# Vector-engine building of the Strassen-style operand sums and differences (S2 to S4, T2 to T4) in the weight-product phase, with its semaphore counts

A Trainium2 kernel in raw Bass, reviewed for correctness before it was run.

## The reference

~~~python
import numpy as np
import jax
import jax.numpy as jnp
def _softmax(x, axis=-1):
    return jax.nn.softmax(x, axis=axis)
def _gelu(x):
    return jax.nn.gelu(x, approximate=True)
def _silu(x):
    return jax.nn.silu(x)
def _sigmoid(x):
    return jax.nn.sigmoid(x)
def _layernorm(x, axis=-1, eps=1e-05):
    m = jnp.mean(x, axis=axis, keepdims=True)
    v = jnp.var(x, axis=axis, keepdims=True)
    return (x - m) / jnp.sqrt(v + eps)
def _scatter_add(tgt, idx, src, axis=0):
    return tgt.at[idx].add(src)
def _segment_sum(src, seg, n):
    return jax.ops.segment_sum(src, seg, n)
kernel_name = 'mk_adaln_ffn_d1_seqx_r4_418668'
def setup_inputs(seed: int=0):
    np.random.seed(seed)
    _w = jnp.asarray
    def _rec_inputs():
        import jax
        import jax.numpy as jnp
        _rk = jax.random.key(seed)
        x = -0.000125 + 0.9999 * jax.random.normal(jax.random.fold_in(_rk, 1), (32, 64, 1024), jnp.float32)
        _lenS = 64 - jax.random.randint(jax.random.fold_in(_rk, 7), (32,), 0, max(1, 64 // 4) + 1, jnp.int32)
        _lenS2 = 64 - jax.random.randint(jax.random.fold_in(_rk, 8), (32,), 0, max(1, 64 // 4) + 1, jnp.int32)
        itok_B_0_7 = jax.random.randint(jax.random.fold_in(_rk, 11), (32,), 0, 8, jnp.int32)
        return (x, itok_B_0_7)
    x, itok_B_0_7 = _rec_inputs()
    def _L0_cond_setup():
        import jax, jax.numpy as jnp
        import numpy as np
        TOP_K = 2
        LANG_BIAS = 5.0
        SCALING = 32.0 / 16.0
        LANGUAGE_PAD_ID = -1
        key = jax.random.key(seed)
        ks = jax.random.split(key, 6)
        B, T, D, O, E, R = (4, 512, 1024, 1024, 8, 16)
        x = jax.random.normal(ks[0], (B, T, D), dtype=jnp.float32)
        language_ids = jax.random.randint(ks[1], (B,), 0, E).astype(jnp.int64)
        W = jax.random.normal(ks[2], (O, D), dtype=jnp.float32) * (1.0 / np.sqrt(D))
        Wr = jax.random.normal(ks[3], (E, D), dtype=jnp.float32) * (1.0 / np.sqrt(D))
        A = jax.random.normal(ks[4], (E, R, D), dtype=jnp.float32) * (1.0 / np.sqrt(D))
        Bm = jax.random.normal(ks[5], (O, R), dtype=jnp.float32) * 0.0
        Bm = jnp.broadcast_to(Bm, (E, O, R)) + jax.random.normal(ks[5], (E, O, R), dtype=jnp.float32) * 0.02
        return {'x': x, 'language_ids': language_ids, 'W': W, 'Wr': Wr, 'A': A, 'B': Bm}
    _L0_cond_all = _L0_cond_setup()
    _L0_cond_in = {k: v for k, v in _L0_cond_all.items() if k in ('W', 'Wr', 'A', 'B')}
    del _L0_cond_all
    def _L0_ffn_setup():
        import jax, jax.numpy as jnp
        import numpy as np
        SCALE = 16.0 / 8.0
        key = jax.random.key(seed)
        ks = jax.random.split(key, 6)
        B, S, IN, OUT, E, R = (4, 512, 1024, 1024, 4, 8)
        x = jax.random.normal(ks[0], (B, S, IN), dtype=jnp.float32)
        W = jax.random.normal(ks[1], (OUT, IN), dtype=jnp.float32) * 0.02
        b = jax.random.normal(ks[2], (OUT,), dtype=jnp.float32) * 0.02
        A = jax.random.normal(ks[3], (E, R, IN), dtype=jnp.float32) * 0.02
        Bm = jax.random.normal(ks[4], (E, OUT, R), dtype=jnp.float32) * 0.02
        Wr = jax.random.normal(ks[5], (E, IN), dtype=jnp.float32) * 0.02
        return {'x': x, 'W': W, 'b': b, 'A': A, 'Bm': Bm, 'Wr': Wr}
    _L0_ffn_all = _L0_ffn_setup()
    _L0_ffn_in = {k: v for k, v in _L0_ffn_all.items() if k in ('W', 'b', 'A', 'Bm', 'Wr')}
    del _L0_ffn_all
    return {'x': x, 'itok_B_0_7': itok_B_0_7, 'L0_cond_W': _L0_cond_in['W'], 'L0_cond_Wr': _L0_cond_in['Wr'], 'L0_cond_A': _L0_cond_in['A'], 'L0_cond_B': _L0_cond_in['B'], 'L0_ffn_W': _L0_ffn_in['W'], 'L0_ffn_b': _L0_ffn_in['b'], 'L0_ffn_A': _L0_ffn_in['A'], 'L0_ffn_Bm': _L0_ffn_in['Bm'], 'L0_ffn_Wr': _L0_ffn_in['Wr']}
def reference(x, itok_B_0_7, L0_cond_W, L0_cond_Wr, L0_cond_A, L0_cond_B, L0_ffn_W, L0_ffn_b, L0_ffn_A, L0_ffn_Bm, L0_ffn_Wr):
    import jax
    import jax.numpy as jnp
    def _L0_cond_ref(x, language_ids, W, Wr, A, B):
        import jax, jax.numpy as jnp
        import numpy as np
        TOP_K = 2
        LANG_BIAS = 5.0
        SCALING = 32.0 / 16.0
        LANGUAGE_PAD_ID = -1
        base = jnp.einsum('btd,od->bto', x, W)
        E = Wr.shape[0]
        logits = jnp.einsum('btd,ed->bte', x.astype(jnp.float32), Wr.astype(jnp.float32))
        expert_targets = language_ids
        valid = expert_targets >= 0
        tgt = jnp.where(valid, expert_targets, 0)
        bias = jax.nn.one_hot(tgt, E, dtype=logits.dtype) * LANG_BIAS
        bias = jnp.where(valid[:, None], bias, 0.0)
        logits = logits + bias[:, None, :]
        topw, topi = jax.lax.top_k(logits, TOP_K)
        weights = jax.nn.softmax(topw, axis=-1)
        gates = jnp.sum(jax.nn.one_hot(topi, E, dtype=weights.dtype) * weights[..., None], axis=-2)
        gates = gates.astype(x.dtype)
        h = jnp.einsum('btd,erd->bter', x, A)
        lora_out = jnp.einsum('bter,bte,eor->bto', h, gates, B)
        return base + SCALING * lora_out
    def _L0_ffn_ref(x, W, b, A, Bm, Wr):
        import jax, jax.numpy as jnp
        import numpy as np
        SCALE = 16.0 / 8.0
        base_out = jnp.einsum('bsi,oi->bso', x, W) + b
        gates = jax.nn.softmax(jnp.einsum('bsi,ei->bse', x, Wr), axis=-1)
        proj_r = jnp.einsum('bsi,eri->bser', x, A)
        lora_out = jnp.einsum('bser,eor->bseo', proj_r, Bm)
        lora_mix = jnp.einsum('bse,bseo->bso', gates * SCALE, lora_out)
        return base_out + lora_mix
    x = x + _L0_ffn_ref(_L0_cond_ref(x, itok_B_0_7, L0_cond_W, L0_cond_Wr, L0_cond_A, L0_cond_B), L0_ffn_W, L0_ffn_b, L0_ffn_A, L0_ffn_Bm, L0_ffn_Wr)
    return x
_drawn_inputs = setup_inputs
def setup_inputs(seed=0):
    import zlib
    import numpy as np
    out = dict(_drawn_inputs(seed))
    spreads = {}
    factors = {'L0_cond_Wr': 6.978, 'L0_ffn_b': 3.315, 'L0_ffn_Wr': 3.433}
    for name, (base, spread) in spreads.items():
        noise = np.random.default_rng([zlib.crc32(name.encode()), seed]).standard_normal(out[name].shape)
        drawn = base * np.exp(spread * noise) if base else spread * noise
        out[name] = jnp.asarray(drawn.astype(out[name].dtype))
    for name, factor in factors.items():
        out[name] = (out[name] * factor).astype(out[name].dtype)
    return out
~~~

## The kernel before

This version passed the check below.

Parts that the change does not touch are left out, as marked.

~~~python
import concourse.bass as bass
from concourse import mybir
from contextlib import ExitStack
def adaln_ffn_kernel(nc, part_2, part_1, part_3, part_4, tokens, gate_proj, mix_rows, language, out):
    F32 = mybir.dt.float32
    F32R = mybir.dt.float32r
    I32 = mybir.dt.int32
    U32 = mybir.dt.uint32
    ALU = mybir.AluOpType
    ACT = mybir.ActivationFunctionType
    AX = mybir.AxisListType
    P = 128
    BANK = 512
    D = out.shape[1]
    KC = D // P
    HALF = KC // 2
    TILES = out.shape[0] // P
    PAIRS = TILES // 2
    E1 = 8
    ER1 = gate_proj.shape[2] - E1
    R1 = ER1 // E1
    E2 = 4
    MIX = mix_rows.shape[0]
# ... lines 24 to 26 left out
    LANG_BIAS = 5.0
    HB = part_4.shape[2]
    HZ = D // 2
    HSEC = HB - HZ
    ROWS_A = HALF * P
    MCOLS = 2 * HB
    WIDE = 354
    HTAIL = HB - WIDE
    ZT = HZ - WIDE
    GH = (ER1 + E1) // 2
    NARROW = GH + HTAIL
    GATE_AT = WIDE - GH
    SEC_AT = GH + ZT
    STORED = 3 * P
    CUT = (0, 2 * P, HB)
    WARM_UP = 7
    STEPS_F = 7 * HALF
    RING = 6
# ... lines 45 to 49 left out
    S_MADE = {S2: 2, S1: 2, S3: 3, S4: 4}
    S_NO_FIRST = {S2: 1, S1: 2, S3: 3, S4: 4}
    S_NO = {S2: 1, S3: 2, S1: 3, S4: 4}
    BANK_A, BANK_B, BANK_C, BANK_D, BANK_T, BANK_U, BANK_WARM = 3, 0, 1, 2, 4, 7, 7
    BANK_NA, BANK_NB, BANK_NC = 6, 7, 4
    FIRST_BANK = (0, 0, 1, 1)
    SECOND_BANK = (2, 3, 6, 7)
    RT_BANK = 4
    ctx = ExitStack()
    with ctx:
        def sb(name, shape, dt=F32):
            return ctx.enter_context(nc.sbuf_tensor(name, shape, dt))
        def sem(name):
            return ctx.enter_context(nc.semaphore(name))
# ... lines 64 to 68 left out
        with nc.sbuf_tensor("c_plain", [P, 4, HALF, HB], F32) as c_plain:
# ... lines 70 to 95 left out
        with nc.sbuf_tensor("bt_high", [P, KC, P], F32R) as bt_high, \
                nc.sbuf_tensor("bt_low", [P, KC, P], F32R) as bt_low:
            pass
        stage = sb("stage", [P, 2, D])
        IN_W = ROWS_A + P + HB
        with nc.sbuf_tensor("in_1", [P, HALF, IN_W], F32) as in_1, \
                nc.sbuf_tensor("in_2", [P, HALF, IN_W], F32) as in_2, \
                nc.sbuf_tensor("in_3", [P, HALF, 2 * ROWS_A + HB], F32) as in_3, \
                nc.sbuf_tensor("in_4", [P, HALF, HB], F32) as in_4, \
                nc.sbuf_tensor("a_sum", [P, HALF, ROWS_A], F32) as a_sum, \
                nc.sbuf_tensor("a_high", [P, RING, ROWS_A], F32R) as a_high, \
                nc.sbuf_tensor("a_low", [P, RING, ROWS_A], F32R) as a_low, \
                nc.sbuf_tensor("b_high", [P, RING, HB], F32R) as b_high, \
                nc.sbuf_tensor("b_low", [P, RING, HB], F32R) as b_low:
# ... lines 110 to 117 left out
        block_pair(B22, "c22", cw_high, cw_low)
        block_pair(T2, "t2", t_high, t_low)
        s_plain = sb("s_plain", [P, 4, HALF, P])
        block_pair(T1, "t1", t_high, t_low)
        u = sb("u", [P, 2, ER1])
        ut_low = sb("ut_low", [P, 2, P], F32R)
# ... lines 124 to 128 left out
        block_pair(B11, "c11", cw_high, cw_low)
        block_pair(T3, "t3", t_high, t_low)
        s_low = sb("s_low", [P, 4, HALF, P], F32R)
        s_high = sb("s_high", [P, 4, HALF, P], F32R)
        block_pair(B21, "c21", cw_high, cw_low)
        block_pair(T4, "t4", t_high, t_low)
        narrow = sb("narrow", [P, 2, 2, NARROW])
        sums = ctx.enter_context(nc.psum_tensor("sums", [P, 8, BANK], F32))
        ut_psum = sums[:, BANK_U, 0:2 * P].rearrange("p (t c) -> p t c", t=2)
        a11 = in_1[:, :, 0:ROWS_A]
        a12 = in_2[:, :, 0:ROWS_A]
        a21 = in_3[:, :, 0:ROWS_A]
        a22 = in_3[:, :, ROWS_A:2 * ROWS_A]
        b11 = in_1[:, :, ROWS_A:ROWS_A + HB]
        b21 = in_2[:, :, ROWS_A:ROWS_A + HB]
        b12 = in_3[:, :, 2 * ROWS_A:2 * ROWS_A + HB]
        b22 = in_4[:, :, :]
        s1 = s2 = a_sum[:, :, :]
        s4, s3 = a12, a21
        t1 = t2 = b11
        t3, t4 = b12, b21
        A_OF = {Q_P2: a12, Q_P1: a11, Q_P5: s1, Q_P3: s4, Q_P6: s2, Q_P7: s3, Q_P4: a22}
        B_OF = {Q_P2: b21, Q_P1: b11, Q_P5: t1, Q_P3: b22, Q_P6: t2, Q_P7: t3, Q_P4: t4}
        LOW_RANK = {Q_P2: HALF, Q_P1: 0, Q_P5: 0, Q_P3: HALF}
# ... lines 153 to 162 left out
        TN_ORDER = (T1, T3, T2, T4)
        here_1 = [sem(f"here_1_{k}") for k in range(HALF)]
        here_2 = [sem(f"here_2_{k}") for k in range(HALF)]
        here_3 = [sem(f"here_3_{k}") for k in range(HALF)]
        here_4 = [sem(f"here_4_{k}") for k in range(HALF)]
        here_2_first = [sem(f"here_2_first_{i}") for i in range(3)]
        gate_here = sem("gate_here")
# ... lines 170 to 182 left out
        op_split = sem("op_split")
        f_s1 = sem("f_s1")
        f_s2 = sem("f_s2")
        f_s3 = sem("f_s3")
        f_s4 = sem("f_s4")
        f_t1 = sem("f_t1")
        f_t2 = sem("f_t2")
        f_t3 = sem("f_t3")
        f_t4 = sem("f_t4")
        stepped = sem("stepped")
        upper_done = sem("upper_done")
# ... lines 194 to 342 left out
        def sync_program(sp):
# ... lines 344 to 351 left out
            for k in range(HALF):
                sp.dma_start(in_4[:, k, :], part_4[k]).then_inc(here_4[k], 16)
            sp.dma_start(gate_in, gate_proj.rearrange("p k c -> p (k c)")).then_inc(gate_here, 16)
            sp.dma_start(mix_in, mix_rows).then_inc(mix_here, 16)
# ... lines 356 to 417 left out
        def scalar_program(act):
# ... lines 419 to 424 left out
            act.wait_ge(here_2_first[0], 16)
            copy(a_high[:, 0, 2 * P:ROWS_A], a12[:, 0, 2 * P:ROWS_A]).then_inc(first_high, 1)
            act.wait_ge(here_2[0], 16)
            copy(a_high[:, 0, 0:2 * P], a12[:, 0, 0:2 * P]).then_inc(first_high, 1)
            act.wait_ge(here_2_first[2], 16)
            copy(b_high[:, 0, CUT[1]:HB], b21[:, 0, CUT[1]:HB]).then_inc(first_high, 1)
            copy(bt_high[:, HALF, :], low_rank_in[Q_P2][:, 0, :]).then_inc(first_high, 1)
            def round_step(n):
# ... lines 433 to 439 left out
                elif q == Q_P5:
                    act.wait_ge(f_s1, k + 1)
                    act.wait_ge(f_t1, k + 1)
                elif q == Q_P3:
                    act.wait_ge(f_s4, k + 1)
                    act.wait_ge(here_4[k], 16)
                elif q == Q_P6:
                    act.wait_ge(f_s2, k + 1)
                    act.wait_ge(f_t2, k + 1)
                elif q == Q_P7:
                    act.wait_ge(f_s3, k + 1)
                    act.wait_ge(f_t3, k + 1)
                else:
                    act.wait_ge(f_t4, k + 1)
                ins = copy(a_high[:, n % RING, :], A_OF[q][:, k, :])
                if n == 1:
# ... lines 456 to 523 left out
            round_step(27)
            act.wait_ge(added_out, 8)
            round_tail(C22)
            act.wait_ge(op_split, STEPS_F)
            act.wait_ge(t1_made, 1)
            round_t(T1, C11)
            round_block(B22, C22)
            act.wait_ge(t2_made, 1)
            round_t(T2, C11)
            act.wait_ge(stepped, STEPS_F)
            round_s(0, S2, s_first)
            round_s(0, S1, s_first)
            act.wait_ge(added_out, 12)
            round_tail(C21)
            round_s(0, S3, s_first)
            round_s(0, S4, s_first)
            act.wait_ge(t3_made, 1)
            round_t(T3, C12)
            round_block(B21, C21)
            def round_tn(n, made):
                act.wait_ge(made, 1)
                copy(tn_high[n], narrow_of(C12 if n == T3 else C11)).then_inc(tn_rounded, 1)
            def round_next(j, n, done):
                act.wait_ge(done, j)
                round_s(j, n)
            def pair(j, first=False, second=False, last=False):
                steady = not first and not second
                if not first:
                    round_next(j, S4, p3_done)
                if second:
                    round_tn(T1, t1n_made)
                    round_tn(T3, t3n_made)
                    act.wait_ge(narrow_ready, 2)
                    round_tn(T2, t2n_made)
                if steady:
                    act.wait_ge(tails_out, j)
                    act.wait_ge(p1n_done, j - 1)
                    copy(narrow[:, 1, 0, :], narrow_bank(BANK_NA)).then_inc(r1n_read, 1)
                    act.wait_ge(p2n_done, j - 1)
                    copy(narrow[:, 0, 0, :], narrow_bank(BANK_NA)).then_inc(n11_out, 1)
                act.wait_ge(top_ready, j + 1)
                for t in range(2):
                    ins = nc.scalar.activation(pair_exp[:, t:t + 1], top[:, t, 0:1], ACT.Exp, bias=top[:, t, 1:2],
                                               scale=-1.0)
                ins.then_inc(pair_exp_ready, 1)
                if not first:
                    act.wait_ge(stored[1], 16 * j)
                act.wait_ge(p1_done, j + 1)
                copy(rows[:, 1, wide_at(0)], bank(BANK_A)).then_inc(r1_read, 1)
                if first:
                    act.wait_ge(t4_made, 1)
                    round_t(T4, C11)
                if steady and not last:
                    round_next(j + 1, S2, p6_done)
                if steady and not last:
                    act.wait_ge(p2_done, j + 1)
                    round_x(j + 1, 0)
                if steady and not last:
                    act.wait_ge(u_half_turned, j - 1)
                    copy(half_of(ut_high, 0), ut_plain_half(0)).then_inc(ut_half_high, 1)
                act.wait_ge(u_turned, j + 1)
                if steady and not last:
                    copy(half_of(ut_high, 1), ut_plain_half(1)).then_inc(ut_high_ready, 1)
                else:
                    copy(ut_high[:, :, :], ut_psum).then_inc(ut_high_ready, 1)
                if second:
                    round_tn(T4, t4n_made)
                    round_next(j + 1, S2, p6_done)
                act.wait_ge(neg_max_ready, j + 1)
                for t in range(2):
                    ins = nc.scalar.activation(y_exp[:, t, :], sec[:, t, 0:E2], ACT.Exp,
                                               bias=neg_max[:, t:t + 1], accum_out=y_sum[:, t:t + 1])
                ins.then_inc(y_exp_ready, 1)
                if not steady:
                    act.wait_ge(p2_done, j + 1)
                    round_x(j + 1, 0)
                act.wait_ge(v_turned, j + 1)
                copy(vt[2 * ER2:3 * ER2, :, :], vt_plain[0:ER2, :, :])
                copy(vt[0:ER2, :, :], vt_plain[0:ER2, :, :]).then_inc(v_rounded, 1)
                if not first and not last:
                    round_next(j + 1, S3, p7_done)
                if not steady:
                    if not first:
                        act.wait_ge(stored[0], 16 * j)
                    act.wait_ge(tails_done, j + 1)
                    copy(rows_tail, tails(GH, SEC_AT)).then_inc(tails_copied, 1)
                if not last:
                    act.wait_ge(p4_done, j + 1)
                    round_x(j + 1, 1)
                if not first:
                    act.wait_ge(stored[0], 16 * j)
                act.wait_ge(a_done, j + 1)
                copy(rows[:, 0, wide_at(0)], bank(BANK_A)).then_inc(a_out, 1)
                if first:
                    round_next(j + 1, S2, p6_done)
                    round_next(j + 1, S3, p7_done)
                if not last:
                    round_next(j + 1, S1, p5_done)
            pair(0, first=True)
            pair(1, second=True)
            with act.Fori(2, PAIRS - 1) as j:
                pair(j)
            pair(PAIRS - 1, last=True)
            act.wait_ge(a_out, PAIRS)
            act.wait_ge(tails_out, PAIRS)
            act.dma_start(out[(TILES - 2) * P:(TILES - 1) * P, stored_at(0)], rows[:, 0, stored_at(0)])\
                .then_inc(stored_a, 16)
        def vector_program(dve):
            dve.wait_ge(ident_made, 2)
            nc.vector.tensor_scalar(vt[3 * ER2:MIX, :, :], ident[3 * ER2:MIX, :].unsqueeze(1).to_broadcast([2, 2, P]),
                                    0.0, 1.0, ALU.mult, ALU.add).then_inc(ones_made, 1)
            def low_part(dst, src, high):
                return nc.vector.tensor_tensor(dst, src, as_f32(high), ALU.subtract)
            def minus(dst, a, b):
                return nc.vector.tensor_tensor(dst, a, b, ALU.subtract)
            dve.wait_ge(here_2_first[1], 16)
            nc.vector.tensor_copy(b_high[:, 0, 0:CUT[1]], b21[:, 0, 0:CUT[1]]).then_inc(first_b_high, 1)
            dve.wait_ge(first_high, 1)
            low_part(a_low[:, 0, 2 * P:ROWS_A], a12[:, 0, 2 * P:ROWS_A], a_high[:, 0, 2 * P:ROWS_A])\
                .then_inc(first_low, 1)
            dve.wait_ge(first_b_high, 1)
            low_part(b_low[:, 0, 0:CUT[1]], b21[:, 0, 0:CUT[1]], b_high[:, 0, 0:CUT[1]]).then_inc(first_low, 1)
            dve.wait_ge(first_high, 2)
            low_part(a_low[:, 0, 0:2 * P], a12[:, 0, 0:2 * P], a_high[:, 0, 0:2 * P]).then_inc(first_low, 1)
            dve.wait_ge(first_high, 3)
            low_part(b_low[:, 0, CUT[1]:HB], b21[:, 0, CUT[1]:HB], b_high[:, 0, CUT[1]:HB]).then_inc(first_low, 1)
            dve.wait_ge(first_high, 4)
            low_part(bt_low[:, HALF, :], low_rank_in[Q_P2][:, 0, :], bt_high[:, HALF, :]).then_inc(op_split, 1)
            def split_step(n):
                q, k = of_step(n)
                dve.wait_ge(op_a_high, n)
                low_part(a_low[:, n % RING, :], A_OF[q][:, k, :], a_high[:, n % RING, :])
                if q in (Q_P2, Q_P1):
                    c = LOW_RANK[q] + k
                    low_part(bt_low[:, c, :], low_rank_in[q][:, k, :], bt_high[:, c, :])
                dve.wait_ge(op_b_high, n - 1)
                low_part(b_low[:, n % RING, :], B_OF[q][:, k, :], b_high[:, n % RING, :]).then_inc(op_split, 1)
            def add_identity(c):
                diagonal = c_plain[:, c, :, :].rearrange("p k c -> p (k c)")
                first = diagonal[:, 0:(HALF - 1) * (HB + P)].rearrange("p (k c) -> p k c", c=HB + P)[:, :, 0:P]
                last = diagonal[:, (HALF - 1) * (HB + P):(HALF - 1) * (HB + P) + P]
                nc.vector.tensor_tensor(first, first, ident[:, :].unsqueeze(1).to_broadcast([P, HALF - 1, P]), ALU.add)
                return nc.vector.tensor_tensor(last, last, ident[:, :], ALU.add)
            def make_s1_t1(k):
                dve.wait_ge(here_3[k], 16)
                nc.vector.tensor_tensor(s1[:, k, :], a21[:, k, :], a22[:, k, :], ALU.add).then_inc(f_s1, 1)
                minus(t1[:, k, :], b12[:, k, :], b11[:, k, :]).then_inc(f_t1, 1)
            def make_s2(k):
                dve.wait_ge(f_s1, k + 1)
                minus(s2[:, k, :], s1[:, k, :], a11[:, k, :]).then_inc(f_s2, 1)
            def make_s4(k):
                dve.wait_ge(f_s2, k + 1)
                minus(s4[:, k, :], a12[:, k, :], s2[:, k, :]).then_inc(f_s4, 1)
            def make_t2(k):
                dve.wait_ge(here_4[k], 16)
                dve.wait_ge(f_t1, k + 1)
                minus(t2[:, k, :], b22[:, k, :], t1[:, k, :]).then_inc(f_t2, 1)
            def make_s3(k):
                dve.wait_ge(f_s1, k + 1)
                minus(s3[:, k, :], a11[:, k, :], a21[:, k, :]).then_inc(f_s3, 1)
            def make_t3(k):
                dve.wait_ge(here_4[k], 16)
                dve.wait_ge(f_t1, k + 1)
                minus(t3[:, k, :], b22[:, k, :], b12[:, k, :]).then_inc(f_t3, 1)
            def make_t4(k):
                dve.wait_ge(f_t2, k + 1)
                minus(t4[:, k, :], b21[:, k, :], t2[:, k, :]).then_inc(f_t4, 1)
            def add_out(q, c, lower, onto):
                if lower:
                    dve.wait_ge(stepped, (q + 1) * HALF)
                else:
                    dve.wait_ge(upper_done, q + 1)
                for p in range(2):
                    nc.vector.tensor_tensor(two_rows(c, lower, p), two_tiles(lower, p), two_rows(onto, lower, p),
                                            ALU.add).then_inc(added_out, 1)
            def split_x(j, odd, x=stage):
                dve.wait_ge(x_rounded[odd], j + 1)
                low_part(st_low[:, odd, :, :].rearrange("p k c -> p (k c)"), x[:, odd, :],
                         st_high[:, odd, :, :].rearrange("p k c -> p (k c)")).then_inc(x_split[odd], 1)
            def split_s(j, n, plain=s_plain, no=S_NO):
                dve.wait_ge(s_rounded, 4 * j + no[n])
                low_part(s_low[:, n, :, :], plain[:, n, :, :], s_high[:, n, :, :]).then_inc(s_split, 1)
            TAIL_ORDER = (C11, C12, C22, C21)
            def add_s(j, n, plain, x=stage):
                def block_of(odd, h):
                    return x[:, odd, h * HALF * P:(h + 1) * HALF * P]
                def s_of(n):
                    return plain[:, n, :, :].rearrange("p k c -> p (k c)")
                if n == S1:
                    if plain is s_plain:
                        dve.wait_ge(s_split, 4 * j)
                    dve.wait_ge(x_here[0], 16 * j + 16)
                    dve.wait_ge(x_here[1], 16 * j + 16)
                    nc.vector.tensor_tensor(s_of(S1), block_of(1, 0), block_of(1, 1), ALU.add).then_inc(s1_made, 1)
                elif n == S2:
                    dve.wait_ge(s1_made, j + 1)
                    minus(s_of(S2), s_of(S1), block_of(0, 0)).then_inc(s_made, 2)
                elif n == S3:
                    minus(s_of(S3), block_of(0, 0), block_of(1, 0)).then_inc(s_made, 1)
                else:
                    dve.wait_ge(s_made, 4 * j + 2)
                    minus(s_of(S4), block_of(0, 1), s_of(S2)).then_inc(s_made, 1)
            MADE = (S1, S2, S3, S4)
            def split_tail(c):
                dve.wait_ge(ct_rounded, TAIL_ORDER.index(c) + 1)
                low_part(tail_part(ct_low, c), tail_of(c), tail_part(ct_high, c)).then_inc(ct_split, 1)
            def split_block(n, c):
                dve.wait_ge(cw_rounded, n + 1)
                low_part(cw_low[n][:, :, :], wide_of(c), cw_high[n][:, :, :]).then_inc(cw_split, 1)
            def split_t(n, c):
                dve.wait_ge(t_rounded, n + 1)
                low_part(t_low[n][:, :, :], wide_of(c), t_high[n][:, :, :]).then_inc(t_split, 1)
            def make_t(dst, a, b, made):
                minus(wide_of(dst), wide_of(a), wide_of(b)).then_inc(made, 1)
            dve.wait_ge(here_2[1], 16)
            nc.vector.tensor_copy(b_high[:, 1, :], b21[:, 1, :]).then_inc(second_b_high, 1)
            dve.wait_ge(second_b_high, 1)
            low_part(b_low[:, 1, :], b21[:, 1, :], b_high[:, 1, :]).then_inc(second_b_low, 1)
            dve.wait_ge(op_a_high, 1)
            low_part(a_low[:, 1, :], a12[:, 1, :], a_high[:, 1, :])
            low_part(bt_low[:, HALF + 1, :], low_rank_in[Q_P2][:, 1, :], bt_high[:, HALF + 1, :]).then_inc(op_split, 1)
            for n in range(2, 8):
                split_step(n)
            make_s1_t1(0)
            make_s1_t1(1)
            split_step(8)
            make_s1_t1(2)
            split_step(9)
            make_s1_t1(3)
            split_step(10)
            for k in range(3):
                make_s2(k)
            make_s4(0)
            split_step(11)
            make_s2(3)
            for k in range(1, HALF):
                make_s4(k)
            make_t2(0)
            dve.wait_ge(rt_read, 1)
            dve.wait_ge(stepped, (Q_P1 + 1) * HALF)
            nc.vector.tensor_tensor(c0_sum[:, 0:CUT[1]], rt_sums(0), c0_sum[:, 0:CUT[1]], ALU.add).then_inc(c0_added, 1)
            nc.vector.tensor_tensor(c0_sum[:, CUT[1]:HB], rt_sums(1), c0_sum[:, CUT[1]:HB], ALU.add)\
                .then_inc(c0_added, 1)
            make_t2(1)
            dve.wait_ge(c0_rounded, 1)
            low_part(c0_low[:, 0, :], c0_sum, c0_high[:, 0, :]).then_inc(c0_split, 1)
            split_step(12)
            make_t2(2)
            make_t2(3)
            split_step(13)
            for k in range(HALF):
                make_s3(k)
            dve.wait_ge(gate_high, 1)
            low_part(ct_low[:, :, :, 0:GH], gate_in.rearrange("p (k h c) -> p k h c", k=KC, h=2),
                     ct_high[:, :, :, 0:GH]).then_inc(gate_split, 1)
            split_step(14)
            dve.wait_ge(copied_out, 4 * (Q_P1 + 1))
            nc.vector.tensor_tensor(c_plain[:, C11, :, :], c_plain[:, C11, :, :], c_plain[:, C21, :, :], ALU.add)\
                .then_inc(c11_made, 1)
            dve.wait_ge(c11_made, 1)
            add_identity(C11).then_inc(c11_made, 1)
            dve.wait_ge(mix_high, 1)
            dve.wait_ge(mask_made, 4)
            nc.vector.tensor_scalar(mix_in, mix_in, mix_is_low[0:MIX, 0:1], None, ALU.mult).then_inc(mix_masked, 1)
            dve.wait_ge(mix_masked, 1)
            nc.vector.scalar_tensor_tensor(out=mix[:, :], in0=as_f32(mix[:, :]), scalar=mix_sign[0:MIX, 0:1],
                                           in1=mix_in, op0=ALU.mult, op1=ALU.add).then_inc(mix_split, 1)
            split_step(15)
            for k in range(HALF):
                make_t3(k)
            dve.wait_ge(lang_here, 16)
            dve.wait_ge(expert_made, 1)
            nc.vector.tensor_copy(lang_f[:, :], lang_i[:, :]).then_inc(vec, 1)
            dve.wait_ge(vec, 1)
            nc.vector.tensor_tensor(lang_bias[:, :, :], lang_f[:, :].unsqueeze(2).to_broadcast([P, TILES, E1]),
                                    expert_no[:, :].unsqueeze(1).to_broadcast([P, TILES, E1]),
                                    ALU.is_equal).then_inc(vec, 1)
            dve.wait_ge(vec, 2)
            nc.vector.tensor_scalar(lang_bias[:, :, :], lang_bias[:, :, :], LANG_BIAS, None, ALU.mult)\
                .then_inc(vec, 1)
            VEC_START = 3
            split_tail(C11)
            split_step(16)
            for k in range(HALF):
                make_t4(k)
            for n in range(17, 20):
                split_step(n)
            dve.wait_ge(copied_out, 4 * (Q_P5 + 1))
            add_identity(C22).then_inc(ident_added, 1)
            dve.wait_ge(stepped, (Q_P3 + 1) * HALF)
            for n in MADE:
                add_s(0, n, s_first, rows)
            dve.wait_ge(c0_rounded, 2)
            low_part(c0_low[:, 1, 0:CUT[1]], rt_sums(0), c0_high[:, 1, 0:CUT[1]])
            low_part(c0_low[:, 1, CUT[1]:HB], rt_sums(1), c0_high[:, 1, CUT[1]:HB]).then_inc(c0_split, 1)
            split_step(20)
            split_x(0, 0, rows)
            split_x(0, 1, rows)
            split_step(21)
            split_step(22)
            dve.wait_ge(copied_out, 4 * (Q_P3 + 1))
            add_out(Q_P6, C12, 0, C12)
            add_out(Q_P6, C12, 1, C12)
            split_step(23)
            split_block(B11, C11)
            dve.wait_ge(added_out, 4)
            make_t(C11, C12, C11, t1_made)
            split_step(24)
            split_step(25)
            split_tail(C12)
            dve.wait_ge(ident_added, 1)
            add_out(Q_P7, C22, 0, C22)
            add_out(Q_P7, C22, 1, C22)
            split_step(26)
            split_step(27)
            split_tail(C22)
            dve.wait_ge(added_out, 8)
            make_t(C12, C22, C12, t3_made)
            split_t(T1, C11)
            make_t(C11, C22, C11, t2_made)
            split_block(B22, C22)
            add_out(Q_P4, C21, 0, C21)
            add_out(Q_P4, C21, 1, C21)
            split_s(0, S2, s_first, S_NO_FIRST)
            split_tail(C21)
            split_t(T2, C11)
            for n in (S1, S3, S4):
                split_s(0, n, s_first, S_NO_FIRST)
            dve.wait_ge(added_out, 12)
            make_t(C11, C21, C11, t4_made)
            split_t(T3, C12)
            def make_tn(dst, a, b, made):
                minus(narrow_of(dst), narrow_of(a), narrow_of(b)).then_inc(made, 1)
            def split_tn(n):
                dve.wait_ge(tn_rounded, TN_ORDER.index(n) + 1)
                low_part(tn_low[n], narrow_of(C12 if n == T3 else C11), tn_high[n]).then_inc(tn_split, 1)
            def add_sums(dst, n, onto):
                return nc.vector.tensor_tensor(dst, n, onto, ALU.add)
            STEPS = 10
            BLOCK = 32
            def turn_u(j):
                dve.wait_ge(u_ready, j + 1)
                for h in range(2):
                    for q in range(h * P // BLOCK // 2, (h + 1) * P // BLOCK // 2):
                        rows_at = slice(q * BLOCK, (q + 1) * BLOCK)
                        for i in range(P // BLOCK):
                            at = slice(i * BLOCK, (i + 1) * BLOCK)
                            ins = nc.vector.transpose(ut_plain_at(at, q * BLOCK, BLOCK), u[rows_at, :, at])
                    ins.then_inc((u_half_turned, u_turned)[h], 1)
            def pair(j, first=False, second=False, last=False):
                steady = not first and not second
                turning = steady and not last
                base = STEPS * j + VEC_START
                step = [0]
                def link(ins):
                    step[0] += 1
                    ins.then_inc(vec, 1)
                    dve.wait_ge(vec, base + step[0])
                def next_s(n):
                    if not last:
                        add_s(j + 1, n, s_plain)
                if not first:
                    split_s(j, S1)
                if steady:
                    dve.wait_ge(r1n_read, j - 1)
                    dve.wait_ge(p6n_done, j - 1)
                    add_sums(narrow[:, 0, 1, :], narrow_bank(BANK_NB), narrow[:, 1, 0, :]).then_inc(u2n_read, 1)
                if not first:
                    split_s(j, S4)
                if second:
                    dve.wait_ge(gate_again, 64)
                    make_tn(C11, C12, C11, t1n_made)
                    make_tn(C12, C22, C12, t3n_made)
                    split_tn(T1)
                    make_tn(C11, C22, C11, t2n_made)
                    split_tn(T3)
                if steady:
                    dve.wait_ge(p7n_done, j - 1)
                    add_sums(narrow[:, 1, 1, :], narrow_bank(BANK_NB), narrow[:, 1, 0, :]).then_inc(u3n_read, 1)
                    next_s(S1)
                    dve.wait_ge(u3n_read, j - 1)
                    dve.wait_ge(p5n_done, j - 1)
                    add_sums(narrow[:, 1, 1, :], narrow_bank(BANK_NC), narrow[:, 1, 1, :]).then_inc(r22n_read, 1)
                    next_s(S2)
                    dve.wait_ge(p4n_done, j - 1)
                    add_sums(narrow[:, 1, 0, :], narrow_bank(BANK_NB), narrow[:, 1, 0, :]).then_inc(n21_out, 1)
                    next_s(S3)
                    dve.wait_ge(u2n_read, j - 1)
                    dve.wait_ge(p3n_done, j - 1)
                    add_sums(narrow[:, 0, 1, :], narrow_bank(BANK_NC), narrow[:, 0, 1, :]).then_inc(n12_out, 1)
                    dve.wait_ge(n11_out, j - 1)
                    dve.wait_ge(r22n_read, j - 1)
                    dve.wait_ge(n21_out, j - 1)
                    dve.wait_ge(n12_out, j - 1)
                    gate_logits = narrow[:, :, :, GH - E1 // 2:GH]
                else:
                    dve.wait_ge(narrow_ready, j + 1)
                    gate_logits = tails(GH - E1 // 2, GH)
                link(nc.vector.tensor_tensor(
                    logits[:, :, :].rearrange("p t (h e) -> p t h e", h=2), gate_logits,
                    lang_bias[:, bass.ds(2 * j, 2), :].rearrange("p t (h e) -> p t h e", h=2), ALU.add))
                dve.sem_inc(carried, 1)
                nc.vector.max(top[:, 0, :], logits[:, 0, :])
                link(nc.vector.max(top[:, 1, :], logits[:, 1, :]))
                dve.sem_inc(carried, 1)
                nc.vector.max_index(top_at[:, 0, :], top[:, 0, :], logits[:, 0, :])
                nc.vector.max_index(top_at[:, 1, :], top[:, 1, :], logits[:, 1, :]).then_inc(top_ready, 1)
                dve.wait_ge(top_ready, j + 1)
                link(nc.vector.tensor_copy(top_at_f[:, :, :], top_at[:, :, 0:2]))
                dve.wait_ge(pair_exp_ready, j + 1)
                link(nc.vector.tensor_scalar(pair_half[:, :], pair_exp[:, :], 0.5, 0.5, ALU.mult, ALU.add))
                nc.vector.reciprocal(pair_scale[:, :], pair_half[:, :])
                nc.vector.tensor_scalar(gate_second[:, 0, :], expert_no[:, :], top_at_f[:, 0, 1:2],
                                        pair_exp[:, 0:1], ALU.is_equal, ALU.mult)
                link(nc.vector.tensor_scalar(gate_second[:, 1, :], expert_no[:, :], top_at_f[:, 1, 1:2],
                                             pair_exp[:, 1:2], ALU.is_equal, ALU.mult))
                nc.vector.scalar_tensor_tensor(out=gates[:, 0, :], in0=expert_no[:, :], scalar=top_at_f[:, 0, 0:1],
                                               in1=gate_second[:, 0, :], op0=ALU.is_equal, op1=ALU.add)
                link(nc.vector.scalar_tensor_tensor(out=gates[:, 1, :], in0=expert_no[:, :],
                                                    scalar=top_at_f[:, 1, 0:1], in1=gate_second[:, 1, :],
                                                    op0=ALU.is_equal, op1=ALU.add))
                HE = E1 // 2
                for t in range(2):
                    proj = narrow[:, t, :, 0:HE * R1] if steady else tail_of_tile(t, 0, HE * R1)
                    ins = nc.vector.scalar_tensor_tensor(
                        out=u[:, t, :].rearrange("p (h e r) -> p h e r", h=2, e=HE),
                        in0=proj.rearrange("p h (e r) -> p h e r", e=HE),
                        scalar=pair_scale[:, t:t + 1],
                        in1=gates[:, t, :].rearrange("p (h e) -> p h e", h=2).unsqueeze(3)
                            .to_broadcast([P, 2, HE, R1]),
                        op0=ALU.mult, op1=ALU.mult)
                ins.then_inc(u_ready, 1)
                if first:
                    split_block(B21, C21)
                def add_u3():
# ... lines 959 to 1067 left out
        def tensor_program(pe):
# ... lines 1069 to 1072 left out
            HH, HL, LH = range(3)
# ... lines 1074 to 1077 left out
            BEGINS = (Q_P2, Q_P1, Q_P6)
            RT_BEGINS = (Q_P2, Q_P1)
# ... lines 1080 to 1332 left out
def kernel(**inputs):
# ... lines 1334 to 1336 left out
    P = 128
    x = np.asarray(inputs["x"])
    batch, seq, D = x.shape
    KC = D // P
    H = D // 2
# ... lines 1342 to 1369 left out
    args = [nc.dram_tensor(n, a.shape, mybir.dt.from_np(a.dtype), kind="ExternalInput").ap()
            for n, a in arrays.items()]
    out = nc.dram_tensor("out", (tokens, D), mybir.dt.float32, kind="ExternalOutput").ap()
# ... lines 1373 to 1376 left out
~~~

## The change

The operand combinations of the seven-product matrix scheme were built one 128-row slice at a time, each as its own Vector instruction with its own increment. Where several slices of S4, T2, S3, T3 or T4 are made back to back, the change builds them with a single instruction over a range of slices and raises the matching semaphore by the number of slices. This pays the fixed per-instruction cost of the Vector engine fewer times. Readers that wait for slice `k + 1` keep their waits unchanged.

~~~diff
--- before.py
+++ after.py
@@ -670,25 +670,25 @@
                 minus(t1[:, k, :], b12[:, k, :], b11[:, k, :]).then_inc(f_t1, 1)
             def make_s2(k):
                 dve.wait_ge(f_s1, k + 1)
                 minus(s2[:, k, :], s1[:, k, :], a11[:, k, :]).then_inc(f_s2, 1)
-            def make_s4(k):
-                dve.wait_ge(f_s2, k + 1)
-                minus(s4[:, k, :], a12[:, k, :], s2[:, k, :]).then_inc(f_s4, 1)
-            def make_t2(k):
-                dve.wait_ge(here_4[k], 16)
-                dve.wait_ge(f_t1, k + 1)
-                minus(t2[:, k, :], b22[:, k, :], t1[:, k, :]).then_inc(f_t2, 1)
-            def make_s3(k):
-                dve.wait_ge(f_s1, k + 1)
-                minus(s3[:, k, :], a11[:, k, :], a21[:, k, :]).then_inc(f_s3, 1)
-            def make_t3(k):
-                dve.wait_ge(here_4[k], 16)
-                dve.wait_ge(f_t1, k + 1)
-                minus(t3[:, k, :], b22[:, k, :], b12[:, k, :]).then_inc(f_t3, 1)
-            def make_t4(k):
-                dve.wait_ge(f_t2, k + 1)
-                minus(t4[:, k, :], b21[:, k, :], t2[:, k, :]).then_inc(f_t4, 1)
+            def make_s4(k, n=1):
+                dve.wait_ge(f_s2, k + n)
+                minus(s4[:, k:k + n, :], a12[:, k:k + n, :], s2[:, k:k + n, :]).then_inc(f_s4, n)
+            def make_t2(k, n=1):
+                for i in range(k, k + n):
+                    dve.wait_ge(here_4[i], 16)
+                dve.wait_ge(f_t1, k + n)
+                minus(t2[:, k:k + n, :], b22[:, k:k + n, :], t1[:, k:k + n, :]).then_inc(f_t2, n)
+            def make_s3():
+                dve.wait_ge(f_s1, HALF)
+                minus(s3, a11, a21).then_inc(f_s3, HALF)
+            def make_t3():
+                dve.wait_ge(f_t1, HALF)
+                minus(t3, b22, b12).then_inc(f_t3, HALF)
+            def make_t4():
+                dve.wait_ge(f_t2, HALF)
+                minus(t4, b21, t2).then_inc(f_t4, HALF)
             def add_out(q, c, lower, onto):
                 if lower:
                     dve.wait_ge(stepped, (q + 1) * HALF)
                 else:
@@ -755,10 +755,9 @@
                 make_s2(k)
             make_s4(0)
             split_step(11)
             make_s2(3)
-            for k in range(1, HALF):
-                make_s4(k)
+            make_s4(1, 3)
             make_t2(0)
             dve.wait_ge(rt_read, 1)
             dve.wait_ge(stepped, (Q_P1 + 1) * HALF)
             nc.vector.tensor_tensor(c0_sum[:, 0:CUT[1]], rt_sums(0), c0_sum[:, 0:CUT[1]], ALU.add).then_inc(c0_added, 1)
@@ -767,13 +766,11 @@
             make_t2(1)
             dve.wait_ge(c0_rounded, 1)
             low_part(c0_low[:, 0, :], c0_sum, c0_high[:, 0, :]).then_inc(c0_split, 1)
             split_step(12)
-            make_t2(2)
-            make_t2(3)
+            make_t2(2, 2)
             split_step(13)
-            for k in range(HALF):
-                make_s3(k)
+            make_s3()
             dve.wait_ge(gate_high, 1)
             low_part(ct_low[:, :, :, 0:GH], gate_in.rearrange("p (k h c) -> p k h c", k=KC, h=2),
                      ct_high[:, :, :, 0:GH]).then_inc(gate_split, 1)
             split_step(14)
@@ -788,10 +785,9 @@
             dve.wait_ge(mix_masked, 1)
             nc.vector.scalar_tensor_tensor(out=mix[:, :], in0=as_f32(mix[:, :]), scalar=mix_sign[0:MIX, 0:1],
                                            in1=mix_in, op0=ALU.mult, op1=ALU.add).then_inc(mix_split, 1)
             split_step(15)
-            for k in range(HALF):
-                make_t3(k)
+            make_t3()
             dve.wait_ge(lang_here, 16)
             dve.wait_ge(expert_made, 1)
             nc.vector.tensor_copy(lang_f[:, :], lang_i[:, :]).then_inc(vec, 1)
             dve.wait_ge(vec, 1)
@@ -803,10 +799,9 @@
                 .then_inc(vec, 1)
             VEC_START = 3
             split_tail(C11)
             split_step(16)
-            for k in range(HALF):
-                make_t4(k)
+            make_t4()
             for n in range(17, 20):
                 split_step(n)
             dve.wait_ge(copied_out, 4 * (Q_P5 + 1))
             add_identity(C22).then_inc(ident_added, 1)
~~~

## The check

The check is the build for the chip, then a run in the instruction-level simulator with its race detector on. The run must end, and the outputs must be finite and agree with the reference within bounds. The ways it can end:

A. it passes
B. a data race: two accesses to the same memory (SBUF, PSUM or DRAM) that nothing orders, a PSUM bank conflict among them
C. a semaphore race: a wait that different increments can meet, or an increment or clear that is not ordered with a wait and can change what the wait sees
D. deadlock or hang: instructions wait on each other for ever, whether the build finds the cycle, the simulator stops, or the run times out
E. NaN or inf turns up in an output or on the way
F. wrong values: finite, but they differ from the reference by more than the check allows
G. a read of memory that was never written or still holds another tile's data, or an access out of bounds
H. the build refuses the kernel: no space, an operand or instruction that the hardware rules do not allow, or a check of the builder such as low-precision accumulation
I. the chip stops the program with an error

## The review, before the run

HALF is 4. The operand blocks are [128, 4, 512] or [128, 4, HB]. The risks are the counts, the dropped waits, the in-place updates and operand legality.

**Increment totals.**
- `f_s4` gets 1 from `make_s4(0)` and 3 from `make_s4(1, 3)`, which makes 4.
- `f_t2` gets 1, 1 and 2, which makes 4.
- `f_s3`, `f_t3` and `f_t4` each get one increment of `HALF`.
- The visible readers in `round_step` wait for at most `k + 1` = 4, as in `act.wait_ge(f_s4, k + 1)`. A jump from 1 to 4 satisfies the waits for 2, 3 and 4 only after all three slices are written.
- Every increment of these semaphores that is shown comes from the Vector engine, so no second source can meet a wait early.

**Increments larger than one on a compute instruction.** The Trainium skill's overview lists compute semaphores as going by 1. The passing version already has `minus(s_of(S2), ...).then_inc(s_made, 2)` on this engine, so 3 and 4 use the same form.

**Read after write on the Vector engine.** The Trainium skill's VectorE page says program order alone does not make this safe, so each wait must cover the whole range.
- `make_s4(1, 3)` waits for `f_s2` at 4, directly after `make_s2(3)`.
- `make_t2(2, 2)` waits for `f_t1` at 4.
- `make_s3` waits for `f_s1` at 4 and `make_t3` for `f_t1` at 4.
- `make_t4` waits for `f_t2` at 4.

Since one engine raises each semaphore, a value of 4 implies that every producing slice is complete.

**The dropped `here_4` waits.** This deserves the least trust. `make_t3` reads all of `b22` but no longer waits for its DMA. The Vector stream has already passed `here_4[0]`, `here_4[1]`, then `here_4[2]` and `here_4[3]` in the three `make_t2` calls, all before `split_step(15)`. A wait orders everything later in the same stream. `add_s` already relies on this: S3 reads `block_of(0, 0)` under the `x_here` waits made for S1.

**In-place overwrites.**
- `s4` lies on `a12`, which ACT rounds at steps 0 to 3. `split_step` waits on `op_a_high` for those steps long before.
- `t2` lies on `t1`, used at steps 8 to 11. Every `make_t2` follows `split_step(11)`, whose waits cover the earlier roundings.
- `s3` lies on `a21` and `t3` on `b12`. Neither raw block is in `A_OF` or `B_OF`; only S1 and T1 read them, and the full waits cover those reads.
- `t4` lies on `b21`, whose product P2 was split long before.

Each merged group was already consecutive at the same place in the stream, so no write moves ahead of another engine's read. Output and in-place input have identical access patterns, so no shifted overlap arises.

**Deadlock.** Each merged instruction waits only for earlier Vector increments or input DMAs. None waits for ACT, TensorE or a ring slot. `make_t2(2, 2)` needs `here_4[3]` slightly earlier than before; that load depends on nothing in this sequence. Delaying intermediate increments blocks nothing that the merged instruction needs.

**Shapes and legality.** `in_1` and `in_2` have the same row pitch and `in_3` a different one, but every operand is one partition dim plus two free dims, such as [128, 4, 512]. Slices `k:k + n` stay in 1:4, 2:4 or 0:1. All operands are fp32 in SBUF starting at partition 0, so the quadrant hazard and PSUM rules do not arise. The shown calls match the new signatures.

**Numerics and initialisation.** Each element gets the same fp32 subtraction of the same sources. No new memory is read.

The remaining doubt is unshown code that reads these semaphores or calls the old helpers. The final counts it would see are unchanged.

Chances: A 94%, B 2%, C 1%, D 1%, E 0%, F 1%, G 0%, H 1%, I 0%.

Forecast: A

## The result

The version passed the check. It also gave the right result on a Trainium2 chip.

## An earlier try

An earlier version of this change failed with a data race:

~~~text
RaceCondition: Single-core race (core 0)
WRITE(a_sum) without proper synchronization with prior op READ(a_sum) which is DVE instruction #38, but this WRITE is only synchronized with DVE instructions through #37.
Prior Instruction I-615 : DVE TensorTensor wait:S[op_a_high]>=9 out=[dt.float32r@a_low_set+1536:[[3072, 128], [1, 512]]] in=[dt.float32@a_sum_set+512:[[2048, 128], [1, 512]], dt.float32@a_high_set+1536:[[3072, 128], [1, 512]]] op=AluOpType.subtract 
Current Instruction I-626 : DVE TensorTensor out=[dt.float32@a_sum_set:[[2048, 128], [1, 1536]]] in=[dt.float32@a_sum_set:[[2048, 128], [1, 1536]], dt.float32@in_1_set:[[4680, 128], [1170, 3], [1, 512]]] op=AluOpType.subtract  update:S[f_s2]+=3
~~~

From that version to this one:

~~~diff
--- before.py
+++ after.py
@@ -662,28 +662,29 @@
                 diagonal = c_plain[:, c, :, :].rearrange("p k c -> p (k c)")
                 first = diagonal[:, 0:(HALF - 1) * (HB + P)].rearrange("p (k c) -> p k c", c=HB + P)[:, :, 0:P]
                 last = diagonal[:, (HALF - 1) * (HB + P):(HALF - 1) * (HB + P) + P]
                 nc.vector.tensor_tensor(first, first, ident[:, :].unsqueeze(1).to_broadcast([P, HALF - 1, P]), ALU.add)
                 return nc.vector.tensor_tensor(last, last, ident[:, :], ALU.add)
             def make_s1_t1(k):
                 dve.wait_ge(here_3[k], 16)
                 nc.vector.tensor_tensor(s1[:, k, :], a21[:, k, :], a22[:, k, :], ALU.add).then_inc(f_s1, 1)
                 minus(t1[:, k, :], b12[:, k, :], b11[:, k, :]).then_inc(f_t1, 1)
-            def make_s2(k, n=1):
-                dve.wait_ge(f_s1, k + n)
-                minus(s2[:, k:k + n, :], s1[:, k:k + n, :], a11[:, k:k + n, :]).then_inc(f_s2, n)
+            def make_s2(k):
+                dve.wait_ge(f_s1, k + 1)
+                minus(s2[:, k, :], s1[:, k, :], a11[:, k, :]).then_inc(f_s2, 1)
             def make_s4(k, n=1):
                 dve.wait_ge(f_s2, k + n)
                 minus(s4[:, k:k + n, :], a12[:, k:k + n, :], s2[:, k:k + n, :]).then_inc(f_s4, n)
-            def make_t2(k):
-                dve.wait_ge(here_4[k], 16)
-                dve.wait_ge(f_t1, k + 1)
-                minus(t2[:, k, :], b22[:, k, :], t1[:, k, :]).then_inc(f_t2, 1)
+            def make_t2(k, n=1):
+                for i in range(k, k + n):
+                    dve.wait_ge(here_4[i], 16)
+                dve.wait_ge(f_t1, k + n)
+                minus(t2[:, k:k + n, :], b22[:, k:k + n, :], t1[:, k:k + n, :]).then_inc(f_t2, n)
             def make_s3():
                 dve.wait_ge(f_s1, HALF)
                 minus(s3, a11, a21).then_inc(f_s3, HALF)
             def make_t3():
                 dve.wait_ge(f_t1, HALF)
                 minus(t3, b22, b12).then_inc(f_t3, HALF)
             def make_t4():
                 dve.wait_ge(f_t2, HALF)
                 minus(t4, b21, t2).then_inc(f_t4, HALF)
@@ -744,35 +745,35 @@
             for n in range(2, 8):
                 split_step(n)
             make_s1_t1(0)
             make_s1_t1(1)
             split_step(8)
             make_s1_t1(2)
             split_step(9)
             make_s1_t1(3)
             split_step(10)
-            make_s2(0, 3)
+            for k in range(3):
+                make_s2(k)
             make_s4(0)
             split_step(11)
             make_s2(3)
             make_s4(1, 3)
             make_t2(0)
             dve.wait_ge(rt_read, 1)
             dve.wait_ge(stepped, (Q_P1 + 1) * HALF)
             nc.vector.tensor_tensor(c0_sum[:, 0:CUT[1]], rt_sums(0), c0_sum[:, 0:CUT[1]], ALU.add).then_inc(c0_added, 1)
             nc.vector.tensor_tensor(c0_sum[:, CUT[1]:HB], rt_sums(1), c0_sum[:, CUT[1]:HB], ALU.add)\
                 .then_inc(c0_added, 1)
             make_t2(1)
             dve.wait_ge(c0_rounded, 1)
             low_part(c0_low[:, 0, :], c0_sum, c0_high[:, 0, :]).then_inc(c0_split, 1)
             split_step(12)
-            make_t2(2)
-            make_t2(3)
+            make_t2(2, 2)
             split_step(13)
             make_s3()
             dve.wait_ge(gate_high, 1)
             low_part(ct_low[:, :, :, 0:GH], gate_in.rearrange("p (k h c) -> p k h c", k=KC, h=2),
                      ct_high[:, :, :, 0:GH]).then_inc(gate_split, 1)
             split_step(14)
             dve.wait_ge(copied_out, 4 * (Q_P1 + 1))
             nc.vector.tensor_tensor(c_plain[:, C11, :, :], c_plain[:, C11, :, :], c_plain[:, C21, :, :], ALU.add)\
                 .then_inc(c11_made, 1)
~~~

## Which parts matter

Each of these was run through the same check:

- the change without its part at lines 759 to 760 (from `for k in range(1, HALF):`) of the kernel before: passed the check

## Why

The change passes because each merged instruction waits for its whole slice range. It is also issued where the Vector engine's earlier reads of the bytes it overwrites are already known to be finished.

**The earlier try.** It also merged three `make_s2` calls into `make_s2(0, 3)`, and it failed.

The prior read is the `a_low` subtraction that waits `S[op_a_high]>=9` and writes ring offset 1536. Since 1536 / 512 = 3 = 9 % 6, it belongs to `split_step(9)`, and it reads `a_sum` slice 1. The write covers slices 0 to 2 of `a_sum`, because `s1 = s2 = a_sum[:, :, :]`.

In code order `make_s1_t1(2)` comes before `split_step(9)`, so a wait of `f_s1` at 3 cannot cover that read. The tool reports ordering only "through #37", and the read is #38. The fault was therefore write after read on one engine, with an in-place write.

The present version returns to `for k in range(3):` with `make_s2(k)`.

**make_s4(1, 3).** It waits for `f_s2` at 1 + 3 = 4. The fourth increment comes from `make_s2(3)`, which stands after `split_step(11)`. By the tool's way of counting ("through #N"), that wait covers every Vector instruction up to `make_s2(3)`. It therefore covers all `low_part` reads of `a12` in steps 0 to 3, and the freshly written `s2` slices. A wait left at `k + 1` = 2 would not cover the `s2` slices 2 and 3 (not run).

**make_t2(2, 2).** It overwrites `t1` slices 2 and 3, which `split_step(10)` and `split_step(11)` read into `b_low`. The `f_s2` wait at 4 comes before this point in the stream and covers both reads.

The loop over `here_4[i]` matters because each slice has its own DMA semaphore. Waiting for `here_4[2]` alone would leave the load of `b22` slice 3 uncovered at this instruction (not run).

**make_s3 and make_t3.** Before these calls, Vector reads `a21` only in the S1 add and `b12` only in the T1 subtraction. `dve.wait_ge(f_s1, HALF)` and `dve.wait_ge(f_t1, HALF)` cover exactly those. `make_t3` dropped its `here_4` waits, but the same stream has already passed all four in the `make_t2` calls.

**make_t4.** It overwrites `b21`, whose Vector reads belong to steps 0 to 3. `dve.wait_ge(f_t2, HALF)` also covers the last `t2` slices.

**Counts.** `f_s4` gets 1 + 3, `f_t2` gets 1 + 1 + 2, and `f_s3`, `f_t3` and `f_t4` get 4 at once. The readers shown wait for at most `k + 1` = 4, so larger steps release them later, never early.

**The part left out.** With the loop of single `make_s4` calls kept, the check also passed. Its last call waits for `f_s2` at 4 too, so the cover for `make_t2(2, 2)` stays.

**Not settled.** The accepted single `make_s2(1)` waits only for `f_s1` at 2, which is no more than the refused version waited for. Yet it overwrites the same slice 1. The visible difference is that its write pattern equals the earlier read's pattern, while the merged write starts 512 elements earlier. That the detector accepts an in-order write over an identical pattern is a guess. The earlier try and this version also differ in `make_t2`, though the race in the message is on `a_sum`, at the instruction that raises `f_s2` by 3.

## On a chip

A simulator pass alone leaves open the timing of real Vector pipelines, and whether compute increments of 3 and 4 work as written, since the Trainium skill's overview lists 1 for compute semaphores. This version gave the right result on a Trainium2 chip, and the code before already used `then_inc(s_made, 2)`; that result does not show what the chip would do with the order refused in the earlier try, which rests on nothing shown.

## The review in hindsight

The forecast was right. The step that decided it was checking each wait against its whole range, above all `f_s2` at 4 for `make_s4(1, 3)` and `f_s1`, `f_t1` and `f_t2` at 4 for the full-block calls.

There is one real gap. The in-place section says "Each merged group was already consecutive at the same place in the stream, so no write moves ahead of another engine's read." That treats only other engines. The earlier try's `make_s2(0, 3)` also merged consecutive calls, and it was refused for a write over a read by the Vector engine itself.

The same gap shows in "Every `make_t2` follows `split_step(11)`, whose waits cover the earlier roundings": those are ScalarE's reads, while `split_step(10)` and `split_step(11)` also read `t1` on Vector. The missing step was to see that `f_s2` at 4, raised after `split_step(11)`, covers those reads. "Output and in-place input have identical access patterns" speaks of one instruction against itself, not against an earlier, narrower read.

## What to carry to other kernels

When single-slice in-place instructions are merged, list every earlier read of the widened output range, reads by the same engine included. For each, find what orders it before the merged write, such as a wait, passed before that write, on an increment that the reading engine itself raises with that read or with a later instruction of its datapath, or an explicit drain of that engine. That the calls were already consecutive is not proof: here one such merge was refused and others passed. Also set each wait to the last slice of the range, and keep one wait per slice where each slice has its own DMA semaphore, unless the same stream has already passed those waits, or a wait on an increment that another engine raised after passing them.
